# Hybrid block: recurrent stack, gated FFN, ALiBi grouped-query attention, second FFN

A Trainium2 kernel in raw Bass, and a series of changes to it. Each change is traced through the code, then its result is given.

`Lane.add` emits one instruction on PE, ACT, DVE or Pool, waits first for the tickets it is given, and, unless `mark=False`, returns a ticket on that engine's semaphore; `Slot.dma` does the same for transfers. `split` turns a tensor into float32r high and low halves, and `mm3` multiplies them in the three passes of `PASSES`. Phase 1 runs four `stack_stream` generators of 512 tokens each, which `in_turn` advances step by step, and then a gated FFN whose effective weights are `ffn_w` multiplied by products of low-rank factors. Each stream uses PSUM banks `2 * s` and `2 * s + 1`; `bank_free` holds the ticket of the last reader of each bank, and lists such as `hidden_free` and `xn_users` do this for SBUF buffers that are used twice. Phase 2 is grouped-query attention over 64 units, and a second FFN adds into `x` and stores it.

## The inputs

The reference program's inputs, by name, type and shape:

~~~text
L0_attn_a_x: float32 [8, 256, 512]
L0_attn_a_Win: float32 [64, 512]
L0_attn_a_bin: float32 [64]
L0_attn_a_ln1_w: float32 [4, 64]
L0_attn_a_ln1_b: float32 [4, 64]
L0_attn_a_phz_re: float32 [4, 64]
L0_attn_a_phz_im: float32 [4, 64]
L0_attn_a_lc_re: float32 [4, 64]
L0_attn_a_lc_im: float32 [4, 64]
L0_attn_a_sc_lin: float32 [4, 64]
L0_attn_a_ln2_w: float32 [4, 64]
L0_attn_a_ln2_b: float32 [4, 64]
L0_attn_a_W1: float32 [4, 256, 64]
L0_attn_a_b1: float32 [4, 256]
L0_attn_a_W2: float32 [4, 64, 256]
L0_attn_a_b2: float32 [4, 64]
L0_attn_a_lnl_w: float32 [64]
L0_attn_a_lnl_b: float32 [64]
L0_attn_a_Wout: float32 [512, 64]
L0_attn_a_bout: float32 [512]
L0_attn_b_Wq: float32 [4096, 512]
L0_attn_b_Wk: float32 [1024, 512]
L0_attn_b_Wv: float32 [1024, 512]
L0_attn_b_Wo: float32 [512, 4096]
L0_attn_b_q_norm_w: float32 [128]
L0_attn_b_k_norm_w: float32 [128]
L0_ffn_gate_w: float32 [1792, 512]
L0_ffn_gate_su: float32 [1792, 4]
L0_ffn_gate_sv: float32 [4, 512]
L0_ffn_up_w: float32 [1792, 512]
L0_ffn_up_su: float32 [1792, 4]
L0_ffn_up_sv: float32 [4, 512]
L0_ffn_down_w: float32 [512, 1792]
L0_ffn_down_su: float32 [512, 4]
L0_ffn_down_sv: float32 [4, 1792]
~~~

## The kernel

This version passes the check below. Parts that the changes do not touch are left out, as marked.

~~~python
from contextlib import ExitStack
import math
import numpy as np
import concourse.bass as bass
from concourse import mybir
F32 = mybir.dt.float32
F32R = mybir.dt.float32r
ALU = mybir.AluOpType
ACT = mybir.ActivationFunctionType
AX = mybir.AxisListType
P = 128
BATCH, SEQ, DM = 8, 256, 512
TOK = BATCH * SEQ
NT = TOK // P
KC = DM // P
BLK = 512
TPB = BLK // P
NBLK = TOK // BLK
DEPTH, DIM, DFF = 4, 64, 256
NG2 = P // DIM
INNER, RANK = 1792, 4
IC = INNER // P
HEADS, KVH, HD = 32, 8, 128
GRP = HEADS // KVH
STILES = SEQ // P
LN_EPS, RMS_EPS = 1e-5, 1e-6
NEG_INF = -1e30
SLOPE0 = 2 ** (-2 ** (-(math.log2(HEADS) - 3)))
SLOPES = [float(np.float32(SLOPE0 * SLOPE0 ** i)) for i in range(HEADS)]
VEC = {}
# ... lines 31 to 34 left out
NVEC = sum(w for _, w in VEC.values())
PASSES = ((0, 0), (0, 1), (1, 0))
class Lane:
    def __init__(self, engine, sem):
        self.engine, self.sem, self.count, self.seen = engine, sem, 0, {}
    def wait(self, *tickets):
        for t in tickets:
            if t is None:
                continue
            if isinstance(t, list):
                self.wait(*t)
                continue
            sem, value = t
            if self.seen.get(id(sem), 0) < value:
                self.seen[id(sem)] = value
                self.engine.wait_ge(sem, value)
    def add(self, fn, *waits, mark=True):
        self.wait(*waits)
        ins = fn(self.engine)
        if not mark:
            return None
        ins.then_inc(self.sem, 1)
        self.count += 1
        return (self.sem, self.count)
    def now(self):
        return (self.sem, self.count) if self.count else None
class Slot:
    def __init__(self, sem):
        self.sem, self.count = sem, 0
    def dma(self, lane, dst, src, *waits):
        lane.wait(*waits)
        self.count += 16
        lane.engine.dma_start(dst, src).then_inc(self.sem, 16)
        return (self.sem, self.count)
def hybrid_block(nc, x_in, win, vecs, b1, w1, w2, wout, bout, ffn_w, lr_long, lr_short, wqkv, wo, qk_w, out, weff_dram):
    with ExitStack() as ctx:
        def sb(name, shape, dt=F32, stack=None):
            return (stack or ctx).enter_context(nc.sbuf_tensor(name, shape, dt))
        def sem(name):
            return ctx.enter_context(nc.semaphore(name))
# ... lines 75 to 77 left out
        psum = ctx.enter_context(nc.psum_tensor("psum", [P, 8, 512], F32))
# ... lines 79 to 90 left out
        def split(src, hi, lo, *ready, on=None):
            t_hi = act.add(lambda e: e.activation(hi, src, ACT.Copy), *ready)
            t_lo = dve.add(lambda e: e.tensor_tensor(lo, src, hi.bitcast(F32), ALU.subtract), t_hi, *ready)
            return t_lo
        def mm(out_ap, lhsT, rhs, start, stop, *waits, mark=False):
            return pe.add(lambda e: e.matmul(out_ap, lhsT, rhs, start=start, stop=stop), *waits, mark=mark)
        def mm3(out_ap, pairs, *waits, start=True, stop=True):
            pe.wait(*waits)
            n, last = 0, len(pairs) * len(PASSES) - 1
            for stat, mov in pairs:
                for a, b in PASSES:
                    t = mm(out_ap, stat[a], mov[b], start and n == 0, stop and n == last, mark=(n == last))
                    n += 1
            return t
# ... lines 105 to 108 left out
        def ln_stats(tiles):
            a, b = tiles[0], tiles[-1] + 1
            for t in tiles:
                t_bn = dve.add(lambda e, t=t: e.bn_stats(ln_bn[:, t % 2, :], x[:, t, :]), x_ready[t])
                t_mv = dve.add(lambda e, t=t: e.bn_aggr(ln_mv[:, t, :], ln_bn[:, t % 2, :]), t_bn)
            t_v = pool.add(lambda e: e.tensor_scalar(ln_var[:, a:b], ln_mv[:, a:b, 1], LN_EPS, None, ALU.add), t_mv)
            return pool.add(lambda e: e.tensor_tensor(ln_rstd[:, a:b], ln_var[:, a:b], mneg_half[:, 0:b - a], ALU.pow),
                            t_v, t_half)
        xn_users = [None, None]
        turn = {"xn": 0}
        def ln_apply(t, t_rstd, xn, bank, hi, lo, *dst_free):
            s = turn["xn"] % 2
            turn["xn"] += 1
            t_xn = dve.add(lambda e: e.tensor_scalar(xn[:, s, :], x[:, t, :], ln_mv[:, t, 0:1], ln_rstd[:, t:t + 1],
                                                     ALU.subtract, ALU.mult), t_rstd, xn_users[s])
            for k in range(KC):
                t_tr = pe.add(lambda e, k=k: e.transpose(psum[:, bank, k * P:(k + 1) * P], xn[:, s, k * P:(k + 1) * P],
                                                         ident[:]), t_xn, t_ident, bank_free[bank], mark=(k == KC - 1))
            xn_users[s] = t_tr
            src = psum[:, bank, :].rearrange("p (k c) -> p k c", k=KC)
            bank_free[bank] = split(src, hi, lo, t_tr, *dst_free)
            return bank_free[bank]
        def barrier(*others):
            marks = [l.now() for l in (pe, act, dve, pool)] + list(others)
            for l in (pe, act, dve, pool):
                l.wait(*marks)
            return marks
        phase1 = ExitStack()
        win_raw = sb("win_raw", [P, KC, DIM], F32, phase1)
        win_hi = sb("win_hi", [P, KC, 3 * DIM], F32R, phase1)
        win_lo = sb("win_lo", [P, KC, 3 * DIM], F32R, phase1)
        vec = sb("vec", [P, NVEC], F32, phase1)
        b1_sb = sb("b1_sb", [P, DEPTH, DFF // P], F32, phase1)
        w1_sb = sb("w1_sb", [P, DEPTH, DFF], F32, phase1)
        w2_sb = sb("w2_sb", [P, DEPTH * (DFF // P), 3 * DIM], F32, phase1)
        wout_sb = sb("wout_sb", [P, DM], F32, phase1)
        bout_sb = sb("bout_sb", [P, DM], F32, phase1)
        center = sb("center", [P, P], F32, phase1)
        blk_mean = sb("blk_mean", [P, NG2], F32, phase1)
        cosT = sb("cosT", [P, DEPTH, SEQ], F32, phase1)
        sinT = sb("sinT", [P, DEPTH, SEQ], F32, phase1)
        sm = sb("sm", [P, 32, DEPTH], F32, phase1)
        NS = NBLK
        SW = BLK // NG2
        SJ = SW // P
        h = [sb(f"h{i}", [P, SW], F32, phase1) for i in range(NS)]
        buf_a, buf_b, buf_c, buf_d, buf_e = ([sb(f"buf_{n}{i}", [P, SW], F32, phase1) for i in range(NS)] for n in "abcde")
        sl = sb("sl", [P, 2, DFF // P, NG2 * SW], F32, phase1)
        svar = sb("svar", [P, NS, SJ * NG2], F32, phase1)
        srstd = sb("srstd", [P, NS, SJ * NG2], F32, phase1)
        def ffn_buffers(stack, tag):
            d = {}
            d["xn"] = sb(f"xn{tag}", [P, 2, DM], F32, stack)
            d["xT"] = [[sb(f"xT{s}{part}{tag}", [P, KC, BLK], F32R, stack) for part in "hl"] for s in range(2)]
            d["wgu"] = [[sb(f"wgu{s}{part}{tag}", [P, 2 * DM], F32R, stack) for part in "hl"] for s in range(2)]
            d["wdn"] = [[sb(f"wdn{s}{part}{tag}", [P, DM], F32R, stack) for part in "hl"] for s in range(3)]
            d["gate"] = sb(f"gate{tag}", [P, 2, BLK], F32, stack)
            d["d"] = sb(f"d{tag}", [P, BLK], F32, stack)
            d["dT"] = [[sb(f"dT{s}{part}{tag}", [P, BLK], F32R, stack) for part in "hl"] for s in range(2)]
            d["xT_free"] = [None, None]
            return d
        F1 = ffn_buffers(phase1, "a")
        weff = sb("weff", [P, 3 * DM], F32, phase1)
        LR_ROWS = 3 * RANK
        long_raw = sl[:].rearrange("p s n c -> p (s n c)")[:, 0:INNER]
        short_raw = stage[:, 1, :].rearrange("p (n d) -> p n d", n=3)
        tab = F1["gate"][:, 0, :].rearrange("p (l t) -> p l t", l=DEPTH)
        tab2 = F1["gate"][:, 1, :].rearrange("p (l t) -> p l t", l=DEPTH)
        long_st = sb("long_st", [P, INNER], F32R, phase1)
        short_st = sb("short_st", [P, 3, DM], F32R, phase1)
        s_vec = Slot(sem("vec_in"))
        for g in range(NG2):
            t_vec = s_vec.dma(sp, vec[g * DIM:(g + 1) * DIM, :], vecs)
        xv = x_in.rearrange("(t p) d -> p t d", p=P)
        for c in range(NBLK):
            t = Slot(sem(f"x_in{c}")).dma(sp, x[:, c * TPB:(c + 1) * TPB, :], xv[:, c * TPB:(c + 1) * TPB, :])
            for j in range(TPB):
                x_ready[c * TPB + j] = t
        t_zero_w2 = pool.add(lambda e: e.memset(w2_sb[:], 0.0))
        t_zero_long = dve.add(lambda e: e.memset(long_raw, 0.0))
# ... lines 189 to 215 left out
        def col(name, layer=None):
            a, w = VEC[name]
            return vec[:, a:a + w] if layer is None else vec[:, a + layer:a + layer + 1]
        cols = {n: i for i, n in enumerate(("m", "a", "b", "q", "z", "ri", "c1", "s1", "r", "rho", "t0", "t1", "t2",
                                            "mt", "za", "zb", "pc", "ps", "pc2", "ps2", "absi"))}
        def C(n):
            return sm[:, cols[n], :]
# ... lines 223 to 225 left out
        def step(lane, fn):
            chain[0] = lane.add(fn, chain[0])
            return chain[0]
        dve.wait(t_vec)
        step(dve, lambda e: e.tensor_scalar(C("m"), col("phz_re"), -1.0, None, ALU.mult))
        step(dve, lambda e: e.tensor_tensor(C("m"), C("m"), col("phz_re"), ALU.max))
# ... lines 232 to 267 left out
        while n < SEQ:
            def wide(name, n=n):
                return sm[:, cols[name], :].rearrange("p (l o) -> p l o", o=1).broadcast_to([P, DEPTH, n])
# ... lines 271 to 279 left out
            chain[0] = pool.add(lambda e, s1=s1, tb=tb: e.tensor_tensor(s1, s1, tb, ALU.add), p4)
            n *= 2
            if n < SEQ:
                step(pool, lambda e: e.tensor_tensor(C("pc2"), C("pc"), C("pc"), ALU.mult))
                step(pool, lambda e: e.tensor_tensor(C("t1"), C("ps"), C("ps"), ALU.mult))
                step(pool, lambda e: e.tensor_tensor(C("ps2"), C("pc"), C("ps"), ALU.mult))
                step(pool, lambda e: e.tensor_tensor(C("pc"), C("pc2"), C("t1"), ALU.subtract))
                step(pool, lambda e: e.tensor_tensor(C("ps"), C("ps2"), C("ps2"), ALU.add))
        t_tables = chain[0]
        t_l = act.add(lambda e: e.activation(long_st[0:96, :], long_raw[0:96, :], ACT.Copy), t_lr)
        t_s = act.add(lambda e: e.activation(short_st[0:96, :, :], short_raw[0:96, :, :], ACT.Copy), t_lr)
        dve.add(lambda e: e.tensor_tensor(long_st[32:64, :], long_raw[32:64, :], long_st[32:64, :].bitcast(F32),
                                          ALU.subtract), t_l)
        t_lowrank = dve.add(lambda e: e.tensor_tensor(short_st[64:96, :, :], short_raw[64:96, :, :],
                                                      short_st[64:96, :, :].bitcast(F32), ALU.subtract), t_s)
        hidden = [sl[:, 0], sl[:, 1], F1["gate"], F1["xn"]]
        hidden_free = [t_lowrank, t_lowrank, t_tables, None]
        def stack_stream(s):
            turn_b = [0]
            def bank():
                turn_b[0] += 1
                return 2 * s + turn_b[0] % 2
            hh, cen, sq, ur, yn, act_y = h[s], buf_a[s], buf_b[s], buf_c[s], buf_d[s], buf_e[s]
            zi, ui, rexp, zr = cen, sq, ur, yn
            tiles = list(range(s * TPB, (s + 1) * TPB))
            xT, hid = F1["xT"][s % 2], hidden[s]
            for j, t in enumerate(tiles):
                c_ = slice(j * P, (j + 1) * P)
                t_x = ln_apply(t, rs0[s], F1["xn"], bank(), xT[0][:, :, c_], xT[1][:, :, c_], F1["xT_free"][s % 2])
                x_read[t] = t_x
                yield
            b = bank()
            pairs = []
            for g in range(NG2):
                w_off = DIM * (NG2 - 1 - g)
                pairs += [((win_hi[:, k, w_off:w_off + P], win_lo[:, k, w_off:w_off + P]),
                           (xT[0][:, k, g * SW:(g + 1) * SW], xT[1][:, k, g * SW:(g + 1) * SW])) for k in range(KC)]
            t_h = mm3(psum[:, b, 0:SW], pairs, t_x, t_winr, bank_free[b])
            F1["xT_free"][s % 2] = t_h
            yield
            t_h = dve.add(lambda e: e.tensor_scalar(hh[:], psum[:, b, 0:SW], col("bin"), None, ALU.add), t_h, t_vec)
            bank_free[b] = t_h
            yield
            def norm(t_h):
                b = bank()
                t_c = mm(psum[:, b, 0:SW], center[:], hh[:], True, True, t_h, t_center, bank_free[b], mark=True)
                yield
                t_cc = dve.add(lambda e: e.tensor_copy(cen[:], psum[:, b, 0:SW]), t_c)
                bank_free[b] = t_cc
                yield
                t_sq = act.add(lambda e: e.activation(sq[:], cen[:], ACT.Square), t_cc)
                yield
                b = bank()
                for j in range(SJ):
                    t_v = mm(psum[:, b, j * NG2:(j + 1) * NG2], sq[:, j * P:(j + 1) * P], blk_mean[:], True, True,
                             t_sq, bank_free[b], mark=(j == SJ - 1))
                yield
                t_e = dve.add(lambda e: e.tensor_scalar(svar[:, s, :], psum[:, b, 0:SJ * NG2], LN_EPS, None, ALU.add), t_v)
                bank_free[b] = t_e
                t_r = pool.add(lambda e: e.tensor_tensor(srstd[:, s, :], svar[:, s, :], mneg_half[:, 0:SJ * NG2],
                                                         ALU.pow), t_e, t_half)
                yield
                t_x = dve.add(lambda e: e.tensor_copy(
                    rexp[:].rearrange("p (j d) -> p j d", d=DIM),
                    srstd[:, s, :].rearrange("p (j o) -> p j o", o=1).broadcast_to([P, SJ * NG2, DIM])), t_r)
                yield
                b = bank()
                for j in range(SJ):
                    t_t = pe.add(lambda e: e.transpose(psum[:, b, j * P:(j + 1) * P], rexp[:, j * P:(j + 1) * P],
                                                       ident[:]), t_x, bank_free[b], mark=(j == SJ - 1))
                yield
                t_y = dve.add(lambda e: e.tensor_tensor(yn[:], cen[:], psum[:, b, 0:SW], ALU.mult), t_t)
                bank_free[b] = t_y
                yield
                return t_y
            for l in range(DEPTH):
                t_y = yield from norm(t_h)
                t_a = act.add(lambda e: e.activation(act_y[:], yn[:], ACT.Silu, bias=col("ln1_b", l),
                                                     scale=col("ln1_w", l)), t_y)
                yield
                cw, sw = cosT[:, l, :], sinT[:, l, :]
                t_ui = pool.add(lambda e: e.tensor_tensor(ui[:], act_y[:], sw, ALU.mult), t_a, t_tables)
                t_ur = dve.add(lambda e: e.tensor_tensor(ur[:], act_y[:], cw, ALU.mult), t_a, t_tables)
                yield
                rho = sm[:, cols["rho"], l:l + 1].broadcast_to([P, SW])
                t_zr = dve.add(lambda e: e.tensor_tensor_scan(zr[:], rho, ur[:], sm[:, cols["za"], l:l + 1],
                                                              ALU.mult, ALU.add), t_ur, t_state)
# ... lines 367 to 371 left out
                yield
                t_h = dve.add(lambda e: e.scalar_tensor_tensor(out=hh[:], in0=ur[:], scalar=col("sc_lin", l), in1=hh[:],
                                                               op0=ALU.mult, op1=ALU.add), t_pr)
                yield
                t_h = dve.add(lambda e: e.scalar_tensor_tensor(out=hh[:], in0=ui[:], scalar=col("sc_lin", l), in1=hh[:],
                                                               op0=ALU.mult, op1=ALU.add), t_h, t_pi)
                yield
                t_y = yield from norm(t_h)
                t_y2 = dve.add(lambda e: e.tensor_scalar(act_y[:], yn[:], col("ln2_w", l), col("ln2_b", l),
                                                         ALU.mult, ALU.add), t_y)
                t = tiles[l]
                x_ready[t] = pool.add(lambda e: e.tensor_tensor(x[:, t, :], x[:, t, :], bout_sb[:], ALU.add),
                                      x_read[t], t_small)
                yield
                t_sl = []
                banks2 = slice(2 * s, 2 * s + 2)
                for c in range(DFF // P):
                    for g in range(NG2):
                        rows = slice(g * DIM, (g + 1) * DIM)
                        t_m = mm(psum[:, 2 * s + g, c * SW:(c + 1) * SW], w1_sb[rows, l, c * P:(c + 1) * P],
                                 act_y[rows, :], True, True, t_y2, t_small, bank_free[2 * s], bank_free[2 * s + 1],
                                 mark=(c == DFF // P - 1))
                        last = [t_m] if g == 0 else last + [t_m]
                yield
                for c in range(DFF // P):
                    t_sl.append(act.add(lambda e: e.activation(
                        hid[:, c, :].rearrange("p (g t) -> p g t", g=NG2), psum[:, banks2, c * SW:(c + 1) * SW],
                        ACT.Silu, bias=b1_sb[:, l, c:c + 1]), last, hidden_free[s], xn_users))
                    yield
                bank_free[2 * s] = bank_free[2 * s + 1] = t_sl[-1]
                b = bank()
                n = 0
                for c in range(DFF // P):
                    for g in range(NG2):
                        off = DIM * (NG2 - 1 - g)
                        n += 1
                        t_m = mm(psum[:, b, 0:SW], w2_sb[:, l * (DFF // P) + c, off:off + P],
                                 hid[:, c, g * SW:(g + 1) * SW], n == 1, n == NG2 * (DFF // P), t_sl[c], bank_free[b],
                                 mark=(n == NG2 * (DFF // P)))
                hidden_free[s] = t_m
                yield
                t_h = dve.add(lambda e: e.scalar_tensor_tensor(out=hh[:], in0=psum[:, b, 0:SW], scalar=col("b2", l),
                                                               in1=hh[:], op0=ALU.add, op1=ALU.add), t_m)
                bank_free[b] = t_h
                yield
            t_y = yield from norm(t_h)
            t_y2 = dve.add(lambda e: e.tensor_scalar(act_y[:], yn[:], col("lnl_w"), col("lnl_b"), ALU.mult, ALU.add),
                           t_y)
            yield
            for n, t in enumerate(tiles):
                g, j = divmod(n, SJ)
                rows = slice(g * DIM, (g + 1) * DIM)
                b = bank()
                t_m = mm(psum[:, b, :], act_y[rows, j * P:(j + 1) * P], wout_sb[rows, :], True, True, t_y2,
                         bank_free[b], mark=True)
                yield
                x_ready[t] = dve.add(lambda e: e.tensor_tensor(x[:, t, :], x[:, t, :], psum[:, b, :], ALU.add),
                                     t_m, x_ready[t])
                bank_free[b] = x_ready[t]
            yield
        GATE, UP, AUX = 4, 5, (6, 7)
        weff_slot = [Slot(sem(f"weff_out{i}")) for i in range(2)]
        weff_saved = [None] * IC
        def ffn(F, make_weff, prep, buffers_free=None, finished=None):
            nseq = NBLK * IC
            wgu_free, wdn_free = [None] * 2, [None] * 3
            gate_free, dT_free, weff_free = [buffers_free] * 2, [None, None], [None]
            d_free = [None]
            aux_turn = [0]
            def fetch(n):
                T, i = divmod(n, IC)
                src = ffn_w[i] if make_weff and T == 0 else weff_dram[i]
                return stage_slot[n % 2].dma(sp, stage[:, n % 2, :], src, stage_free[n % 2],
                                                None if make_weff and T == 0 else weff_saved[i])
            def weights(n, t_raw):
                T, i = divmod(n, IC)
                raw, s, sd = stage[:, n % 2, :], n % 2, n % 3
                def split_both(src, *w):
                    t = split(src[:, 0:2 * DM], F["wgu"][s][0][:], F["wgu"][s][1][:], *w, wgu_free[s])
                    return [t, split(src[:, 2 * DM:], F["wdn"][sd][0][:], F["wdn"][sd][1][:], *w, wdn_free[sd])]
                if not (make_weff and T == 0):
                    stage_free[s] = split_both(raw, t_raw)
                    return stage_free[s]
                cols_ = slice(i * P, (i + 1) * P)
                for kind in range(3):
                    b = AUX[aux_turn[0] % 2]
                    aux_turn[0] += 1
                    if kind < 2:
                        for k in range(KC):
                            t_m = mm(psum[:, b, k * P:(k + 1) * P], short_st[0:96, kind, k * P:(k + 1) * P],
                                     long_st[0:96, cols_], True, True, t_lowrank, bank_free[b], mark=(k == KC - 1))
                    else:
                        t_m = mm(psum[:, b, :], long_st[0:96, cols_], short_st[0:96, kind, :], True, True, t_lowrank,
                                 bank_free[b], mark=True)
                    part = slice(kind * DM, (kind + 1) * DM)
                    t_w = dve.add(lambda e, b=b, part=part: e.tensor_tensor(weff[:, part], raw[:, part], psum[:, b, :],
                                                                            ALU.mult), t_m, t_raw, weff_free[0])
                    bank_free[b] = t_w
                stage_free[s] = t_w
                t = split_both(weff[:], t_w)
                weff_saved[i] = weff_slot[i % 2].dma(sp, weff_dram[i], weff[:], t_w, weff_saved[i - 2] if i >= 2 else None)
                weff_free[0] = [t, weff_saved[i]]
                return t
            t_raw = {n: fetch(n) for n in range(2)}
# ... lines 476 to 486 left out
            for T in range(NBLK):
# ... lines 488 to 490 left out
                for i in range(IC):
# ... lines 492 to 517 left out
                    def down(T=T, i=i, s=s, t_ds=t_ds, wd=wd, sd=n % 3):
                        for j in range(TPB):
                            c_ = slice(j * P, (j + 1) * P)
                            pairs = [((F["dT"][s][0][:, c_], F["dT"][s][1][:, c_]), (wd[0][:], wd[1][:]))]
                            t_m = mm3(psum[:, j, :], pairs, t_ds, bank_free[j] if i == 0 else None,
                                      start=(i == 0), stop=(i == IC - 1))
                            if i == IC - 1:
                                t = T * TPB + j
                                x_ready[t] = dve.add(lambda e, t=t, j=j: e.tensor_tensor(
                                    x[:, t, :], x[:, t, :], psum[:, j, :], ALU.add), t_m, x_ready[t])
                                bank_free[j] = x_ready[t]
                        wdn_free[sd] = dT_free[s] = t_m
                        if i == IC - 1 and finished:
                            finished(T)
                    if t_next is None:
                        try:
                            next(ahead)
                        except StopIteration as stop:
                            t_next = stop.value
                    yield
                while t_next is None and T + 1 < NBLK:
                    try:
                        next(ahead)
                    except StopIteration as stop:
                        t_next = stop.value
                t_xT = t_next
            down()
        def block_norm(F, T):
            tiles = list(range(T * TPB, (T + 1) * TPB))
            rs = ln_stats(tiles)
            yield
            xT = F["xT"][T % 2]
            for j, t in enumerate(tiles):
                c_ = slice(j * P, (j + 1) * P)
                t_x = ln_apply(t, rs, F["xn"], AUX[j % 2], xT[0][:, :, c_], xT[1][:, :, c_], F["xT_free"][T % 2])
                yield
            return t_x
        def in_turn(streams):
            live = list(streams)
            while live:
                for g in list(live):
                    if next(g, "end") == "end":
                        live.remove(g)
        streams = [stack_stream(s_) for s_ in range(NS)]
        stage_free[1] = t_lowrank
        for pair in (streams[0:2], streams[2:4]):
            for _ in range(TPB + 2):
                for g in pair:
                    next(g)
        ffn1 = ffn(F1, True, lambda T: block_norm(F1, T), buffers_free=hidden_free)
        next(ffn1)
        in_turn(streams)
        xn_users[:] = [list(hidden_free)] * 2
        for _ in ffn1:
            pass
        KVQ = 2 * HD + GRP * HD
        def load_halves(src):
            half = src.shape[-1] // 2
            return [stage_slot[n].dma(sp, stage[:, n, 0:half], src[:, n * half:(n + 1) * half], stage_free[n])
                    for n in range(2)]
        t_kvq_raw = load_halves(wqkv[0])
        marks = barrier(*weff_saved)
        phase1.close()
        phase2 = ExitStack()
        def sb2(name, shape, dt=F32):
            return sb(name, shape, dt, phase2)
        axT = [sb2(f"axT_{p}", [P, KC, TOK], F32R) for p in "hl"]
        wkvq = [sb2(f"wkvq_{p}", [P, KC, KVQ], F32R) for p in "hl"]
        wo_s = [sb2(f"wo_{p}", [P, GRP, DM], F32R) for p in "hl"]
        qT = [sb2(f"qT_{p}", [P, GRP, SEQ], F32R) for p in "hl"]
        kT = [sb2(f"kT_{p}", [P, SEQ], F32R) for p in "hl"]
        vv = [[sb2(f"v{s}_{p}", [P, STILES, HD], F32R) for p in "hl"] for s in range(2)]
        oT = [sb2(f"oT_{p}", [P, GRP, SEQ], F32R) for p in "hl"]
        q_tok = sb2("q_tok", [P, STILES, GRP * HD])
        k_tok = sb2("k_tok", [P, STILES, HD])
        squares = sb2("squares", [P, GRP * HD])
        SC = P + SEQ
# ... lines 595 to 610 left out
        KV, QB, WO = 4, (5, 6), 7
# ... lines 612 to 620 left out
        def split_kv(t_raw):
            src = stage[:].rearrange("p a (k n) -> p (a k) n", n=KVQ)[:, :, 0:2 * HD]
            ready_w["kv"] = split(src, wkvq[0][:, :, 0:2 * HD], wkvq[1][:, :, 0:2 * HD], t_raw, free_w["kv"])
        def split_q(half, t_raw):
            k = slice(half * KC // 2, (half + 1) * KC // 2)
            src = stage[:, half, :].rearrange("p (k n) -> p k n", n=KVQ)[:, :, 2 * HD:]
            ready_w["q", half] = split(src, wkvq[0][:, k, 2 * HD:], wkvq[1][:, k, 2 * HD:], t_raw[half], free_w["q"])
            stage_free[half] = [ready_w["kv"], ready_w["q", half]]
        def split_wo(half, t_raw):
            hs = slice(half * GRP // 2, (half + 1) * GRP // 2)
            src = stage[:, half, 0:GRP // 2 * DM].rearrange("p (h n) -> p h n", n=DM)
            ready_w["wo", half] = split(src, wo_s[0][:, hs, :], wo_s[1][:, hs, :], t_raw[half], free_w["wo"])
            stage_free[half] = ready_w["wo", half]
# ... lines 634 to 637 left out
        def norm_rows(t):
            t_xn[0] = dve.add(lambda e: e.tensor_scalar(xn_a[:], x[:, t, :], ln_mv[:, t, 0:1], ln_rstd[:, t:t + 1],
                                                        ALU.subtract, ALU.mult), rs[t // TPB], xn_read[0])
        def norm_transpose(t, bank=WO):
            for k in range(KC):
                t_tr = pe.add(lambda e: e.transpose(psum[:, bank, k * P:(k + 1) * P], xn_a[:, k * P:(k + 1) * P],
                                                    ident[:]), t_xn[0], bank_free[bank], mark=(k == KC - 1))
            xn_read[0] = t_tr
            c_ = slice(t * P, (t + 1) * P)
            t_ax[t] = bank_free[bank] = split(psum[:, bank, :].rearrange("p (k c) -> p k c", k=KC),
                                              axT[0][:, :, c_], axT[1][:, :, c_], t_tr)
        t_al, al_free = [None], [None]
        def alibi_tables(g):
            for hd in range(GRP):
                t_al[0] = dve.add(lambda e, hd=hd: e.scalar_tensor_tensor(
                    out=alibi[:, hd, :], in0=rel[:], scalar=SLOPES[g * GRP + hd], in1=future[:],
                    op0=ALU.mult, op1=ALU.add), t_fut, al_free[0])
# ... lines 655 to 682 left out
        def k_transpose(u):
            for t in range(STILES):
                t_t = pe.add(lambda e, t=t: e.transpose(psum[:, KV, t * P:(t + 1) * P], k_tok[:, t, :], ident[:]),
                             tk["k"], bank_free[KV], mark=(t == STILES - 1))
            ft["k_tok"] = t_t
            tk["kT"] = bank_free[KV] = split(psum[:, KV, 0:SEQ], kT[0][:], kT[1][:], t_t, ft["kT"])
# ... lines 689 to 707 left out
        def q_scale(u, t):
            t_q = dve.add(lambda e: e.tensor_tensor(
                q_tok[:, t, :].rearrange("p (h d) -> p h d", h=GRP),
                psum[:, QB[t], :].rearrange("p (h d) -> p h d", h=GRP),
                r_q[:, t, :].rearrange("p (h o) -> p h o", o=1).broadcast_to([P, GRP, HD]), ALU.mult),
                tk["qr", t], ft["q_tok"][t])
            bank_free[QB[t]] = t_q
            tk["q", t] = t_q
        def q_transpose(u, t):
            for hd in range(GRP):
                t_t = pe.add(lambda e, hd=hd: e.transpose(psum[:, QB[t], hd * P:(hd + 1) * P],
                                                          q_tok[:, t, hd * HD:(hd + 1) * HD], ident[:]),
                             tk["q", t], bank_free[QB[t]], mark=(hd == GRP - 1))
            ft["q_tok"][t] = t_t
            c_ = slice(t * P, (t + 1) * P)
            tk["qT", t] = bank_free[QB[t]] = split(psum[:, QB[t], :].rearrange("p (h c) -> p h c", h=GRP),
                                                   qT[0][:, :, c_], qT[1][:, :, c_], t_t, ft["qT"])
        def scores(u, hd):
# ... lines 726 to 733 left out
            for t in range(STILES):
                a, b_ = part[t]
                t_b = dve.add(lambda e, t=t, a=a, b_=b_: e.tensor_tensor_reduce(
                    biased[:, s, a:b_], psum[:, hd, a:b_], alibi[:, hd, a:b_], -1.0, 3e38, ALU.add, ALU.min,
                    nmax[:, hd, t:t + 1]), t_m, t_al[0], ft["biased"][s])
                t_e = act.add(lambda e, t=t, a=a, b_=b_: e.activation(
                    prob[:, hd, a:b_], biased[:, s, a:b_], ACT.Exp, bias=nmax[:, hd, t:t + 1], scale=-1.0,
                    accum_out=esum[:, hd, t:t + 1]), t_b, ft["prob"][hd])
            bank_free[hd] = al_free[0] = t_b
# ... lines 743 to 749 left out
        def p_transpose(u, hd):
            s = hd % 2
            for n in range(SC // P):
                t_t = pe.add(lambda e: e.transpose(psum[:, hd, n * P:(n + 1) * P], prob[:, hd, n * P:(n + 1) * P],
                                                   ident[:]), tk["p", hd], bank_free[hd], mark=(n == SC // P - 1))
            ft["prob"][hd] = t_t
            tk["pT", hd] = bank_free[hd] = split(psum[:, hd, 0:SC], pT[0][:, s, :], pT[1][:, s, :], t_t, ft["pT"])
        def attend(u, pair):
            v = vv[u % 2]
            b = 2 * pair
            both = psum[:, b, :].rearrange("p (h c) -> p h c", h=2)
            mm3(both, [((v[0][:, 0, :], v[1][:, 0, :]), (pT[0][:, :, 0:SEQ], pT[1][:, :, 0:SEQ]))],
                tk["pT", b], tk["pT", b + 1], tv[u % 2], bank_free[b], stop=False)
            t_m = mm3(both[:, :, P:SEQ], [((v[0][:, 1, :], v[1][:, 1, :]), (pT[0][:, :, SEQ:], pT[1][:, :, SEQ:]))],
                      start=False)
            ft["pT"] = t_m
            ft["v"][u % 2] = t_m
            tk["oT", pair] = bank_free[b] = split(both, oT[0][:, b:b + 2, :], oT[1][:, b:b + 2, :], t_m, ft["oT"])
        def out_proj(u, t):
            g, b = divmod(u, BATCH)
            tile = b * STILES + t
            c_ = slice(t * P, (t + 1) * P)
            pe.wait(bank_free[WO])
            for hd in range(GRP):
                t_m = mm3(psum[:, WO, :], [((oT[0][:, hd, c_], oT[1][:, hd, c_]), (wo_s[0][:, hd, :], wo_s[1][:, hd, :]))],
                          tk["oT", hd // 2], ready_w["wo", hd // (GRP // 2)], start=(hd == 0), stop=(hd == GRP - 1))
            if t == STILES - 1:
                ft["oT"] = t_m
                if b == BATCH - 1:
                    free_w["wo"] = t_m
            x_ready[tile] = dve.add(lambda e: e.tensor_tensor(x[:, tile, :], x[:, tile, :], psum[:, WO, :], ALU.add),
                                    t_m, x_ready[tile])
            bank_free[WO] = x_ready[tile]
        tv = [None, None]
        units = KVH * BATCH
        ahead = 2
        split_kv(t_kvq_raw)
        norm_rows(0)
        norm_transpose(0, QB[0])
        norm_rows(1)
        norm_transpose(1, QB[1])
        kv_proj(0)
        tv[0] = tk["v"]
        for half in range(2):
            split_q(half, t_kvq_raw)
        t_wo_raw = load_halves(wo[0])
        alibi_tables(0)
        for t in range(STILES):
# ... lines 798 to 804 left out
        for u in range(units):
# ... lines 806 to 810 left out
            if fresh:
                norm_rows(fresh[0])
            if b == BATCH - 1 and nxt:
                alibi_tables(g + 1)
            if nxt:
                kv_proj(u + 1)
                tv[(u + 1) % 2] = tk["v"]
            if b == BATCH - 1 and nxt:
                split_q(1, t_kvq_raw)
                t_wo_raw = load_halves(wo[g + 1])
# ... lines 821 to 862 left out
        def store(T):
            tiles = range(T * TPB, (T + 1) * TPB)
            if T < NBLK - 1:
                stored.append(Slot(sem(f"x_out{T}")).dma(
                    sp, ov[:, tiles[0]:tiles[-1] + 1, :], x[:, tiles[0]:tiles[-1] + 1, :], x_ready[tiles[-1]]))
            else:
                for t in tiles:
                    stored.append(Slot(sem(f"x_out_tile{t}")).dma(sp, ov[:, t, :], x[:, t, :], x_ready[t]))
        for _ in ffn(F2, False, lambda T: block_norm(F2, T), finished=store):
            pass
        sp.wait(*stored)
        phase3.close()
def kernel(**inputs):
# ... lines 876 to 885 left out
    def in_out(w):
        return w.reshape(IC, P, KC, P).transpose(0, 3, 2, 1).reshape(IC, P, DM)
# ... lines 888 to 891 left out
    def by_group(w, n):
        return w.reshape(KVH, n, KC, P).transpose(0, 3, 2, 1)
# ... lines 894 to 899 left out
    for name, v in (("x", x), ("win", win), ("vecs", vecs), ("b1", b1), ("w1", w1), ("w2", w2), ("wout", wout),
# ... lines 901 to 904 left out
        args.append(nc.dram_tensor(name, arrays[name].shape, F32, kind="ExternalInput").ap())
    args.append(nc.dram_tensor("out", (TOK, DM), F32, kind="ExternalOutput").ap())
    args.append(nc.dram_tensor("weff_dram", (IC, P, 3 * DM), F32, kind="Internal").ap())
# ... lines 908 to 911 left out
~~~

## The check

Each version is built for the chip and then run in the instruction-level simulator with its race detector on. The run must end, and the outputs must be finite and agree with the reference within bounds. A version can fail by a data race (a PSUM bank conflict among them), a semaphore race, a deadlock, NaN or inf, wrong values, a read of memory that it has not written, or a refusal by the build. The simulator fills memory that was never written with NaN and refuses most reads of bytes that still belong to an earlier tile.

## Change 1, to the kernel above

~~~diff
--- before.py
+++ after.py
@@ -292,8 +292,7 @@
                                           ALU.subtract), t_l)
         t_lowrank = dve.add(lambda e: e.tensor_tensor(short_st[64:96, :, :], short_raw[64:96, :, :],
                                                       short_st[64:96, :, :].bitcast(F32), ALU.subtract), t_s)
-        hidden = [sl[:, 0], sl[:, 1], F1["gate"], F1["xn"]]
-        hidden_free = [t_lowrank, t_lowrank, t_tables, None]
+        free = {("sl", s_): t_lowrank for s_ in range(2)}
         def stack_stream(s):
             turn_b = [0]
             def bank():
@@ -302,7 +301,7 @@
             hh, cen, sq, ur, yn, act_y = h[s], buf_a[s], buf_b[s], buf_c[s], buf_d[s], buf_e[s]
             zi, ui, rexp, zr = cen, sq, ur, yn
             tiles = list(range(s * TPB, (s + 1) * TPB))
-            xT, hid = F1["xT"][s % 2], hidden[s]
+            xT, hid = F1["xT"][s % 2], sl[:, s % 2]
             for j, t in enumerate(tiles):
                 c_ = slice(j * P, (j + 1) * P)
                 t_x = ln_apply(t, rs0[s], F1["xn"], bank(), xT[0][:, :, c_], xT[1][:, :, c_], F1["xT_free"][s % 2])
@@ -384,21 +383,17 @@
                                       x_read[t], t_small)
                 yield
                 t_sl = []
-                banks2 = slice(2 * s, 2 * s + 2)
                 for c in range(DFF // P):
+                    b = bank()
                     for g in range(NG2):
                         rows = slice(g * DIM, (g + 1) * DIM)
-                        t_m = mm(psum[:, 2 * s + g, c * SW:(c + 1) * SW], w1_sb[rows, l, c * P:(c + 1) * P],
-                                 act_y[rows, :], True, True, t_y2, t_small, bank_free[2 * s], bank_free[2 * s + 1],
-                                 mark=(c == DFF // P - 1))
-                        last = [t_m] if g == 0 else last + [t_m]
-                yield
-                for c in range(DFF // P):
-                    t_sl.append(act.add(lambda e: e.activation(
-                        hid[:, c, :].rearrange("p (g t) -> p g t", g=NG2), psum[:, banks2, c * SW:(c + 1) * SW],
-                        ACT.Silu, bias=b1_sb[:, l, c:c + 1]), last, hidden_free[s], xn_users))
+                        t_m = mm(psum[:, b, g * SW:(g + 1) * SW], w1_sb[rows, l, c * P:(c + 1) * P], act_y[rows, :],
+                                 True, True, t_y2, t_small, bank_free[b], mark=(g == NG2 - 1))
                     yield
-                bank_free[2 * s] = bank_free[2 * s + 1] = t_sl[-1]
+                    t_sl.append(act.add(lambda e: e.activation(hid[:, c, :], psum[:, b, :], ACT.Silu,
+                                                               bias=b1_sb[:, l, c:c + 1]), t_m, free["sl", s % 2]))
+                    bank_free[b] = t_sl[c]
+                    yield
                 b = bank()
                 n = 0
                 for c in range(DFF // P):
@@ -408,7 +403,7 @@
                         t_m = mm(psum[:, b, 0:SW], w2_sb[:, l * (DFF // P) + c, off:off + P],
                                  hid[:, c, g * SW:(g + 1) * SW], n == 1, n == NG2 * (DFF // P), t_sl[c], bank_free[b],
                                  mark=(n == NG2 * (DFF // P)))
-                hidden_free[s] = t_m
+                free["sl", s % 2] = t_m
                 yield
                 t_h = dve.add(lambda e: e.scalar_tensor_tensor(out=hh[:], in0=psum[:, b, 0:SW], scalar=col("b2", l),
                                                                in1=hh[:], op0=ALU.add, op1=ALU.add), t_m)
@@ -432,10 +427,10 @@
         GATE, UP, AUX = 4, 5, (6, 7)
         weff_slot = [Slot(sem(f"weff_out{i}")) for i in range(2)]
         weff_saved = [None] * IC
-        def ffn(F, make_weff, prep, buffers_free=None, finished=None):
+        def ffn(F, make_weff, prep, buffers_free=(), finished=None):
             nseq = NBLK * IC
             wgu_free, wdn_free = [None] * 2, [None] * 3
-            gate_free, dT_free, weff_free = [buffers_free] * 2, [None, None], [None]
+            gate_free, dT_free, weff_free = [list(buffers_free)] * 2, [None, None], [None]
             d_free = [None]
             aux_turn = [0]
             def fetch(n):
@@ -564,10 +559,9 @@
             for _ in range(TPB + 2):
                 for g in pair:
                     next(g)
-        ffn1 = ffn(F1, True, lambda T: block_norm(F1, T), buffers_free=hidden_free)
+        ffn1 = ffn(F1, True, lambda T: block_norm(F1, T), buffers_free=[t_tables])
         next(ffn1)
         in_turn(streams)
-        xn_users[:] = [list(hidden_free)] * 2
         for _ in ffn1:
             pass
         KVQ = 2 * HD + GRP * HD
~~~

The change keeps all hidden activations in `sl[:, s % 2]` under a shared `free` entry, and gives each `w1_sb` chunk one PSUM bank. Two things are to be checked: whether both `NG2` matmuls of a chunk, from different `rows`, can share bank `b` under one mark, and whether each Silu output in `sl[:, s % 2]` survives under `in_turn` until its stream's `w2_sb` matmuls read it.

`rows = slice(g * DIM, (g + 1) * DIM)` is partitions 0-63, then 64-127, so a chunk's two matmuls sit on different row tiles of the PE array. Both write all 128 partitions of bank `b`, columns 0-255 and 256-511. `mark=(g == NG2 - 1)` leaves the first without an increment, and `Lane.wait` drops the second's `t_y2, t_small, bank_free[b]` as already seen, so no wait stands between them. The Trainium skill's TensorE page says that matmuls in distinct row groups run concurrently. Its PSUM page says that row tiles writing one bank and quadrant collide and that software must order them. Nothing orders these two, so stream 0's first chunk conflicts.

After six steps each, `in_turn` keeps the four streams level. Streams 0 and 2 issue their first Silu into `sl[:, 0]` in one pass, both waiting for `free["sl", 0]`, still `t_lowrank`; stream 0's `w2_sb` matmuls are issued three yields later. Stream 2 overwrites those activations unordered. This second fault comes later, since stream 0's `w1_sb` pair precedes every such Silu.

Verdict: it fails with a data race.

Result: the version failed with a data race.

~~~text
PsumBankConflict: PSUM bank conflict (core 0): PE WRITE(psum) and the earlier PE WRITE(psum) both use PSUM bank 0, partitions 0-31, and nothing orders them: the earlier instruction is PE instruction #210 and engine PE is only synchronized with PE instructions through #209. PSUM collision: two Tensor Engine matmuls from different row tiles (stationary operands at SBUF partitions 0 and 64, tiling mode 64x128) write the same PSUM bank quadrant (partitions 0-127 and 0-127) without ordering. The PE array runs different row tiles of one tiling mode concurrently; on trn2 this is NRT error 1004 (PSUM_COLLISION) at 4 or more fp32 columns per matmul and silently wrong sums at 1-2 columns. Order the two with a semaphore wait, or put them on different banks. (neuron-cc's scheduler fences such pairs, in a pass concourse does not run; Tile serializes the accesses to each PSUM bank.)
[cut]
~~~

## Change 2, to the kernel above

~~~diff
--- before.py
+++ after.py
@@ -148,6 +148,7 @@
         cosT = sb("cosT", [P, DEPTH, SEQ], F32, phase1)
         sinT = sb("sinT", [P, DEPTH, SEQ], F32, phase1)
         sm = sb("sm", [P, 32, DEPTH], F32, phase1)
+        STEPS_APART = 7
         NS = NBLK
         SW = BLK // NG2
         SJ = SW // P
@@ -552,12 +553,13 @@
                 t_x = ln_apply(t, rs, F["xn"], AUX[j % 2], xT[0][:, :, c_], xT[1][:, :, c_], F["xT_free"][T % 2])
                 yield
             return t_x
-        def in_turn(streams):
-            live = list(streams)
+        def in_turn(streams, apart):
+            live, turn = list(enumerate(streams)), 0
             while live:
-                for g in list(live):
-                    if next(g, "end") == "end":
-                        live.remove(g)
+                for n, g in list(live):
+                    if turn >= n * apart and next(g, "end") == "end":
+                        live.remove((n, g))
+                turn += 1
         streams = [stack_stream(s_) for s_ in range(NS)]
         stage_free[1] = t_lowrank
         for pair in (streams[0:2], streams[2:4]):
@@ -566,7 +568,7 @@
                     next(g)
         ffn1 = ffn(F1, True, lambda T: block_norm(F1, T), buffers_free=hidden_free)
         next(ffn1)
-        in_turn(streams)
+        in_turn(streams, apart=STEPS_APART)
         xn_users[:] = [list(hidden_free)] * 2
         for _ in ffn1:
             pass
~~~

The change makes `in_turn` start each stack stream `STEPS_APART` turns after the one before it, instead of advancing all four together. Two things are to be checked: whether the waits on `hidden_free`, `xn_users` and `bank_free` order every shared buffer and bank without relying on equal progress, and whether `in_turn` still runs every stream to its end before `ffn1` resumes.

Before `in_turn`, each stream has taken `TPB + 2` = 6 steps: four `ln_apply` calls, the `mm3` on `F1["xT"]` and the add into `hh`. The printed steps that remain write buffers selected by `s`, such as `h[s]`, `buf_a[s]` and `svar[:, s, :]`, or the stream's own tiles of `x`. `bank()` gives only banks `2 * s` and `2 * s + 1`, and the printed matmuls there wait for `bank_free`. `hidden[s]` is one region per stream. Its Silus wait for `hidden_free[s]`, first `t_lowrank`, `t_tables` or `None`, then the stream's previous `w2_sb` matmuls, and for `xn_users`, the last transposes from both slots of `F1["xn"]`. Inside a stream the printed uses of its own buffers are chained through its own tickets, such as `t_h`, `t_y` and `t_sl`. No printed wait in these steps counts on another stream's position, and tickets exist only for emitted instructions, so none points forward.

`live` starts with four pairs, and a pair leaves only when `next(g, "end")` returns `"end"`; a bare `yield` returns `None`. Stream 3 is passed over until turn 21 but stays in `live`, while `turn += 1` runs every pass. All four end before `ffn1` resumes, so `hidden_free` holds its final tickets.

Verdict: it passes the check.

Result: the version passed the check.

## Change 3, to the kernel above

~~~diff
--- before.py
+++ after.py
@@ -560,14 +560,12 @@
                         live.remove(g)
         streams = [stack_stream(s_) for s_ in range(NS)]
         stage_free[1] = t_lowrank
-        for pair in (streams[0:2], streams[2:4]):
-            for _ in range(TPB + 2):
-                for g in pair:
-                    next(g)
-        ffn1 = ffn(F1, True, lambda T: block_norm(F1, T), buffers_free=hidden_free)
+        for _ in range(TPB + 2):
+            for g in streams:
+                next(g)
+        ffn1 = ffn(F1, True, lambda T: block_norm(F1, T), buffers_free=[t_tables])
         next(ffn1)
         in_turn(streams)
-        xn_users[:] = [list(hidden_free)] * 2
         for _ in ffn1:
             pass
         KVQ = 2 * HD + GRP * HD
~~~

The change runs the first `TPB + 2` steps of all four streams together, passes `[t_tables]` as `buffers_free`, and drops the `xn_users` reset. Two things are to be checked: whether each stream's halves in `F1["xT"][s % 2]` stay intact until its own `mm3` has read them, and whether `ffn1`'s writes to `F1["gate"]` and `F1["xn"]` remain ordered after the `w2_sb` matmuls that read them.

`xT, hid = F1["xT"][s % 2], hidden[s]` gives streams 1 and 3 the same `F1["xT"][1]`, and streams 0 and 2 the other. Each of the first four steps now runs `ln_apply` for all four streams into the same columns `c_`, while `F1["xT_free"][s % 2]` is still `None`. In step four, stream 3's `split` writes columns 384-511 of `F1["xT"][1]`. In step five, stream 1's `mm3` reads columns 256-511 for `g` 1. It waits for its own `t_x`, for `t_winr`, and for `bank_free[3]`, its own third `split`. PE's newest DVE wait is stream 3's `t_xn`, which precedes that stream's last `split`. Nothing orders the read against that write: a race. Stream 0's `mm3` also reads stream 2's tokens; that write is ordered by the same `t_xn`, so only values go wrong there.

For `F1["xn"]`, `ln_stats` waits for stream 0's final `x_ready`, behind `wout_sb` matmuls issued a whole `norm` after stream 3's last `w2_sb` matmuls, and the TensorE page has matmuls complete in program order. The lines writing `F1["gate"]` are left out; the race precedes them.

Verdict: it fails with a data race.

Result: the version failed with a data race.

~~~text
RaceCondition: Single-core race (core 0)
READ(xT1ha) without proper synchronization with prior op WRITE(xT1ha) which is Activation instruction #20, but this READ is only synchronized with Activation instructions through #19.
Prior Instruction I-572 : ACT Activation wait:S[pe_done]>=16 out=[dt.float32r@xT1ha_set+384:[[2048, 128], [512, 4], [1, 128]]] in=[dt.float32@psum_set+3072:[[4096, 128], [1, 512]], 0, 1, 0] func=ActivationFunctionType.Copy  update:S[act_done]++1
Current Instruction I-612 :  PE Matmult out=[dt.float32@psum_set+1536:[[4096, 128], [1, 256]]] in=[dt.float32r@xT1ha_set+256:[[2048, 128], [1, 256]], dt.float32r@win_hi_set:[[768, 128], [1, 128]]] start_tensor_calc=False stop_tensor_calc=False tile_size=(128, 128) tile_position=(0, 0) 
~~~
